# A change to a kernel

A Trainium2 kernel in raw Bass. Each change is traced through the code before it is run; then its result is given, and at the end why.

## The inputs

From the reference program:

~~~python
kernel_name = 'mk_recurrent_d1_jaxref_r4_53a5fc'
~~~

The reference program's inputs, by name, type and shape:

~~~text
L0_attn_x: float32 [1, 2048, 512]
L0_attn_Wq: float32 [512, 2048]
L0_attn_Wk: float32 [512, 2048]
L0_attn_Wv: float32 [512, 2048]
L0_attn_Wz: float32 [512, 2048]
L0_attn_Wa: float32 [512, 16]
L0_attn_Wb: float32 [512, 16]
L0_attn_conv_q_w: float32 [2048, 4]
L0_attn_conv_k_w: float32 [2048, 4]
L0_attn_conv_v_w: float32 [2048, 4]
L0_attn_norm_w: float32 [2048]
L0_attn_Wout: float32 [2048, 512]
L0_ffn_up_weight: float32 [2048, 512]
L0_ffn_down_weight: float32 [512, 2048]
L0_ffn_up_scale: float32 [2048]
L0_ffn_down_scale: float32 [512]
L0_ffn_output_scale: float32 [1]
~~~

## The kernel

This version passes the check below. Parts that the changes do not touch are left out, as marked.

~~~python
import concourse.bass as bass
from concourse import mybir
from collections import namedtuple
from contextlib import ExitStack
def gated_recurrent_block_kernel(
    nc: bass.Bass,
    x: bass.AP,
    wq: bass.AP,
    wk: bass.AP,
    wv: bass.AP,
    wz: bass.AP,
    wa: bass.AP,
# ... lines 13 to 26 left out
    out: bass.AP,
):
    fp32 = mybir.dt.float32
# ... lines 30 to 35 stand in the diff
    HD = wq.shape[1]
    D = P
    H = HD // D
    FH = up_t.shape[1]
    FT = FH // P
    CH = 512
    G = S // CH
    BC = CH // P
    NB = S // P
    LAGS = 4
    HALO = LAGS - 1
    TAPS = 4
    BW = P + LAGS
    AB = 2 * H
    LN_EPS, RMS_EPS, NORM_FLOOR = 1e-5, 1e-6, 1e-24
    SCALE = float(D) ** -0.5
    C_ID, C_SEL, C_HALO, C_BAND, C_PER, C_WIN = 0, P, 2 * P, 3 * P, 3 * P + BW, 3 * P + BW + LAGS
    WIN = 2 * LAGS
    o_scratch = nc.dram_tensor("o_scratch", [HD, S], fp32).ap()
    rq_scratch = nc.dram_tensor("rq_scratch", [G, P + LAGS, BC], fp32).ap()
    def wait(eng, sem, count):
        if isinstance(count, int) and count <= 0:
            return
        eng.wait_ge(sem, count)
    top = ExitStack()
    with top:
        def sb(name, shape, dt=fp32, at=top):
            return at.enter_context(nc.sbuf_tensor(name, shape, dt))
        def sem(name, at=top):
            return at.enter_context(nc.semaphore(name))
        const = sb("const", [P, masks.shape[1]])
        neg_half = sb("neg_half", [P, 2 * NB])
# ... lines 68 to 70 left out
        sq_sum = sb("sq_sum", [P, S])
# ... lines 72 to 74 left out
        o_done, out_sq_done, sq_added = (sem(n) for n in ("o_done", "out_sq_done", "sq_added"))
        nw_sb = sb("nw_sb", [P, H])
        us_sb = sb("us_sb", [P, FT])
        WG = 2
        up_raw = sb("up_raw", [P, 2, KT, WG * P])
        down_raw = sb("down_raw", [P, 2, WG, HID])
        up_in = [sem(f"up_in{i}") for i in range(2)]
        down_in = [sem(f"down_in{i}") for i in range(2)]
        def load_up(sp, i):
            sp.dma_start(up_raw[:, i % 2, :, :],
                         up_t.rearrange("(t p) n -> p t n", p=P)[:, :, i * WG * P:(i + 1) * WG * P]
                         ).then_inc(up_in[i % 2], 16)
        def load_down(sp, i):
# ... lines 88 to 95 stand in the diff
        ident = const[:, C_ID:C_ID + P]
        sel_own = const[:, C_SEL:C_SEL + P]
        sel_next = const[:, C_HALO:C_HALO + P]
        band = const[:, C_BAND:C_BAND + BW]
        period = const[:, C_PER:C_PER + LAGS]
        window = const[:, C_WIN:C_WIN + WIN]
        banks = [top.enter_context(nc.psum_tensor(f"bank{i}", [P, 512], fp32)) for i in range(4)]
# ... lines 103 to 105 left out
        with ExitStack() as att:
            gap_w = sb("gap_w", [P, 24], at=att)
            raw = {n: sb(f"raw_{n}", [P, KT, D], at=att) for n in "qkvz"}
            w_hi = {n: sb(f"whi_{n}", [P, KT, D], f32r, at=att) for n in "qkvz"}
            w_lo = {n: sb(f"wlo_{n}", [P, KT, D], f32r, at=att) for n in "qkvz"}
            cos = sb("cos", [P, S], at=att)
            sin = sb("sin", [P, S], at=att)
            y = {n: sb(f"y_{n}", [P, 2, CH], at=att) for n in "qkv"}
            rot = {"k": sb("rot_k", [P, S], at=att)}
            v_tok = sb("v_tok", [P, NB, D], at=att)
            coef = sb("coef", [P, 2, BC, BW], at=att)
            rot["q"] = sb("rot_q", [P, S + LAGS], at=att)
            u = {n: sb(f"u_{n}", [P, 2, CH + HALO], at=att) for n in "qkv"}
            cw = {n: sb(f"cw_{n}", [P, H * TAPS], at=att) for n in "qkv"}
            gate0 = sb("gate0", [P, NB, H * LAGS], at=att)
            norms = sb("norms", [P, 2, 2 * BC], at=att)
            rnorm = sb("rnorm", [P, 2, 2 * BC], at=att)
            rq_win = sb("rq_win", [P, 2, WIN, BC], at=att)
# ... lines 124 to 127 left out
            swapped = {n: sb(f"swapped_{n}", [P, 2, CH], at=att) for n in "qk"}
            z_act = sb("z_act", [P, 2, CH], at=att)
            out_sq = sb("out_sq", [P, CH], at=att)
            o_buf = sb("o_buf", [P, 2, CH], at=att)
# ... lines 132 to 135 left out
        def w_slice(n, h):
            return w_dram[n].rearrange("(t p) n -> p t n", p=P)[:, :, bass.ds(h * D, D)]
        ffn = ffn_and_output(nc, locals())
        att_sync, att_gpsimd, att_scalar, att_vector, att_tensor = attention(nc, locals())
        ffn_sync, ffn_gpsimd, ffn_scalar, ffn_vector, ffn_tensor = ffn.programs
# ... lines 141 to 158 left out
        def _(pe):
            att_tensor(pe)
            ffn_tensor(pe)
# ... lines 162 to 171 stand in the diff
        env[n] for n in ("const", "neg_half", "x_hi", "x_lo", "sq_sum", "ident", "sel_own", "sel_next", "band",
                         "period", "window", "banks", "pair", "banks2", "halves", "cw", "gate0", "raw", "w_hi",
                         "w_lo", "raw_in", "whi_done", "wlo_done", "w_slice", "nw_sb", "us_sb", "o_scratch",
                         "up_raw", "down_raw", "ones", "ones_set", "o_stored", "o_done", "out_sq_done",
                         "sq_added", "rq_scratch", "ffn"))
    (cos, sin, y, rot, v_tok, coef, u, swapped, norms, rnorm, rq_win, rq_own, gate_k, gates, z_act, out_sq, o_buf,
     carry) = (
        env[n] for n in ("cos", "sin", "y", "rot", "v_tok", "coef", "u", "swapped", "norms", "rnorm", "rq_win",
                         "rq_own", "gate_k", "gates", "z_act", "out_sq", "o_buf", "carry"))
    NC = H * G
    HALF = D // 2
    bank_qv, bank_kz = banks[0], banks[1]
    bank_tqv, bank_tk = banks[2], banks[3]
    HALF_CH = CH // 2
    two = halves[:, :].rearrange("p (a n) -> p a n", a=2)
    out_sums, out_begin, out_spill = two[:, :, 0:HALF_CH], two[:, :, 0:LAGS], two[:, :, HALF_CH:HALF_CH + LAGS]
# ... lines 188 to 190 left out
    homes = (flat(up_raw[:, :, :, :], 4), flat(down_raw[:, :, :, :], 4), flat(v_tok[:, :, :], 3),
# ... lines 192 to 194 left out
    stats = spare[:, 0:6 * NB].rearrange("p (b n) -> p b n", b=NB)
    mean_var = spare[:, 6 * NB:8 * NB].rearrange("p (b n) -> p b n", b=NB)
    rstd = spare[:, 8 * NB:9 * NB]
    AHEAD = BC + 1
    by_act = [b for b in range(NB) if b >= AHEAD and (b - AHEAD) % 2 == 0]
    unused = y["v"]
    ab_raw, ab_hi, ab_lo = raw["z"], w_hi["z"], w_lo["z"]
    ab_t = rot["q"][0:AB, 0:S]
# ... lines 203 to 208 stand in the diff
    HALF_NB = NB // 2
    const_in = sem("const_in")
# ... lines 211 to 240 left out
    silu_done = {n: sem(f"silu_done_{n}") for n in "qkv"}
    tap_done = {n: sem(f"tap_done_{n}") for n in "qkv"}
# ... lines 243 to 249 stand in the diff
    floor_done = sem("floor_done")
    root_done = sem("root_done")
    rnorm_done = sem("rnorm_done")
# ... lines 253 to 259 stand in the diff
    gates_done = sem("gates_done")
    gated = sem("gated")
    coef_done = sem("coef_done")
    out_done = sem("out_done")
    spill_saved = sem("spill_saved")
    out_joined = sem("out_joined")
    z_done = sem("z_done")
# ... lines 267 to 272 stand in the diff
    def back(h, g, k):
        h2, g2 = (h, g - k) if g >= k else (h - 1, g - k + G)
        if isinstance(h2, int) and not 0 <= h2 < H:
            return None
        return h2, g2
# ... lines 278 to 286 left out
    def is_start(h, g):
        return isinstance(h, int) and h == 0 and g == 0
    def is_end(h, g):
        return is_last(h) and g == G - 1
    def is_last(h):
        return isinstance(h, int) and h >= H - 1
    def cols(g):
        return slice(g * CH, (g + 1) * CH)
    def on_sync(sp):
        def load_x(g):
            sp.dma_start(xt[g], x_view[:, g * BC:(g + 1) * BC, :]).then_inc(x_in[BC + g - 1], 16)
        x_view = env["x"].rearrange("(b p) d -> p b d", p=P)
        for b in range(BC):
            sp.dma_start(xt[0][:, b, :], x_view[:, b, :]).then_inc(x_in[b], 16)
            if b == 0:
                sp.dma_start(const[:, :], env["masks"]).then_inc(const_in, 16)
        load_x(1)
        wait(sp, ab_zeroed, 1)
        sp.dma_start(ab_raw[:, :, 0:H], env["wa"].rearrange("(t p) n -> p t n", p=P)).then_inc(ab_in, 16)
        sp.dma_start(ab_raw[:, :, H:AB], env["wb"].rearrange("(t p) n -> p t n", p=P)).then_inc(ab_in, 16)
# ... lines 307 to 311 left out
        for n in "qkv":
            sp.dma_start(cw[n][:, :], env[f"conv_{n}"]).then_inc(small_in, 16)
        sp.dma_start(nw_sb[:, :], env["norm_w"]).then_inc(small_in, 16)
        sp.dma_start(us_sb[:, :], env["up_scale"]).then_inc(small_in, 16)
        sp.dma_start(cos[:, :], env["rope_cos"]).then_inc(tables_in, 16)
        sp.dma_start(sin[:, :], env["rope_sin"]).then_inc(tables_in, 16)
# ... lines 318 to 320 left out
        def store_rq(g1, c):
            wait(sp, root_done, c)
            own = rnorm[:, g1 % 2, 0:BC]
            sp.dma_start(rq_scratch[g1, 0:P, :], own).then_inc(rq_stored, 16)
            sp.dma_start(rq_scratch[g1, P:P + LAGS, 0:BC - 1], own[0:LAGS, 1:BC]).then_inc(rq_stored, 16)
            first = own[0:LAGS, 0:1] if g1 > 0 else rot["q"][0:LAGS, S:S + 1]
            sp.dma_start(rq_scratch[(g1 - 1) % G, P:P + LAGS, BC - 1:BC], first,
                         allow_slow_non_contiguous=True).then_inc(rq_stored, 16)
        def load_rq(g2, c, arrived=rq_in):
            wait(sp, rq_stored, 48 * c)
            runs = bass.AP(tensor=rq_scratch.tensor, offset=rq_scratch[g2].offset,
                           ap=[[LAGS * BC, P // LAGS], [0, LAGS], [1, WIN * BC]])
            sp.dma_start(rq_win[:, g2 % 2, :, :].rearrange("p j b -> p (j b)"), runs).then_inc(arrived, 16)
        def store_o(h3, g3, k):
            wait(sp, o_done, k + 1)
            sp.dma_start(o_scratch[bass.ds(h3 * D, D), cols(g3)], o_buf[:, g3 % 2, :]
# ... lines 337 to 340 left out
        def step(h, g):
            c = h * G + g
            if not is_last(h):
                if g == 0:
                    for n in "qkv":
# ... lines 346 to 373 stand in the diff
        store_o(H - 1, G - 2, NC - 2)
        store_o(H - 1, G - 1, NC - 1)
    def on_gpsimd(pool):
        def root_of_variance(b):
            before = len([i for i in by_act if i < b])
            if b in by_act:
                pool.wait_ge(squares_summed, before + 1)
                nc.gpsimd.tensor_scalar(rstd[:, b:b + 1], mean_var[:, b, 1:2], 1.0 / HID, LN_EPS,
                                        ALU.mult, ALU.add).then_inc(var_eps, 1)
            else:
                pool.wait_ge(moments, b + 1 - before)
                nc.gpsimd.tensor_scalar(rstd[:, b:b + 1], mean_var[:, b, 1:2], LN_EPS, None, ALU.add
# ... lines 386 to 389 left out
        def mean_from_sum(i):
            mean = mean_var[:, by_act[i], 0:1]
            pool.wait_ge(x_summed, i + 1)
            nc.gpsimd.tensor_scalar(mean, mean, -1.0 / HID, None, ALU.mult).then_inc(minus_mean, 1)
# ... lines 394 to 408 left out
        for b in range(BC, NB):
# ... lines 410 to 418 left out
        nc.gpsimd.memset(sq_sum[:, :], 0.0).then_inc(cleared, 1)
# ... lines 420 to 422 left out
        def roots(h1, g1, c):
            wait(pool, norms_done, c)
            pool.sem_inc(norms_seen, 1)
            nc.gpsimd.tensor_scalar(norms[:, g1 % 2, :], norms[:, g1 % 2, :], NORM_FLOOR, None, ALU.max
# ... lines 427 to 429 left out
            nc.gpsimd.tensor_tensor(rnorm[:, g1 % 2, :], norms[:, g1 % 2, :],
                                    neg_half[:, 0:2 * BC], ALU.pow).then_inc(root_done, 1)
        def gate_keys(h1, g1, c):
            wait(pool, root_done, c)
            nc.gpsimd.tensor_tensor(
                gate_k[:, g1, :, :], gate0[:, g1 * BC:(g1 + 1) * BC, bass.ds(h1 * LAGS, LAGS)],
                rnorm[:, g1 % 2, BC:2 * BC][:, :, None].broadcast_to([P, BC, LAGS]),
# ... lines 437 to 444 stand in the diff
                                    ).then_inc(rq_masked, 1)
            wait(pool, rq_masked, k + 1)
            nc.gpsimd.tensor_tensor(rq_own[:, :, :], win[:, 0:LAGS, :], win[:, LAGS:WIN, :], ALU.add
                                    ).then_inc(rq_joined, 1)
            wait(pool, rq_joined, k + 1)
            wait(pool, rnorm_done, k + 1)
# ... lines 451 to 460 stand in the diff
            wait(pool, turned_v, c - 1)
# ... lines 462 to 488 stand in the diff
            nc.scalar.activation(ab_t[:, g * CH:(g + 1) * CH], ab_banks[g % 2][0:AB, :], ACT.Copy
                                 ).then_inc(abt_done, 1)
        def sum_x(i):
# ... lines 492 to 495 left out
            nc.scalar.activation(unused[:, 0, :], xt[b // BC][:, b % BC, :], ACT.Copy,
                                 accum_out=mean_var[:, b, 0:1]).then_inc(x_summed, 1)
        def sum_squares_of_x(i):
# ... lines 499 to 502 left out
            nc.scalar.activation(unused[:, 1, :], xt[b // BC][:, b % BC, :], ACT.Square,
                                 bias=mean_var[:, b, 0:1], accum_out=mean_var[:, b, 1:2]
                                 ).then_inc(squares_summed, 1)
        for b in range(NB):
# ... lines 507 to 531 left out
        def silu_and_tap(n, bank, h, g, c):
            wait(act, proj_done[n], c + 1)
            wait(act, conv_done[n], DVE_TAPS[n] * (c - 1))
            nc.scalar.activation(u[n][:, g % 2, HALO:], bank[:, :], ACT.Silu).then_inc(silu_done[n], 1)
            wait(act, conv_done[n], DVE_TAPS[n] * c)
            wait(act, silu_done[n], 2 * c + 1)
            if n == "v":
                wait(act, last_tap_added, 16 * (c - 1))
# ... lines 540 to 546 stand in the diff
            else:
                nc.scalar.activation(u[n][:, 0, 0:HALO], rot["q"][:, S:S + HALO], ACT.Copy
                                     ).then_inc(silu_done[n], 1)
            nc.scalar.activation(y[n][:, g % 2, :], u[n][:, g % 2, 0:CH], ACT.Copy,
# ... lines 551 to 555 left out
        silu_and_tap("q", bank_qv, 0, 0, 0)
# ... lines 557 to 561 left out
        def copy_v(g1, c):
            wait(act, turned_v, c)
            wait(act, out_done, c - 3)
            nc.scalar.activation(v_tok[:, g1 * BC:(g1 + 1) * BC, :],
                                 bank_tqv[:, :].rearrange("p (b d) -> p b d", b=BC),
                                 ACT.Copy).then_inc(v_tok_done, 1)
        def save_spill(g3, c):
            wait(act, out_done, c - 2)
# ... lines 570 to 602 stand in the diff
            if g == 3 and not is_last(h):
                split_hi("k", h + 1, c)
                split_hi("v", h + 1, c)
            elif g == 3:
                for n in "qkvz":
# ... lines 608 to 613 stand in the diff
                copy_v(at[1], c)
            if is_start(h, g - 1):
# ... lines 616 to 619 left out
            if at := back(h, g, 3):
                save_spill(at[1], c)
# ... lines 622 to 649 stand in the diff
            if b < BC:
                dve.wait_ge(x_in[b], 16)
# ... lines 652 to 656 left out
        def normalize(b):
            part = xt[b // BC][:, b % BC, :]
            dve.wait_ge(rstd_done, b + 1)
            nc.vector.tensor_scalar(part, part, mean_var[:, b, 0:1], rstd[:, b:b + 1],
                                    ALU.add if b in by_act else ALU.subtract, ALU.mult
# ... lines 662 to 667 left out
        for b in range(NB + 4):
# ... lines 669 to 671 left out
            if b < NB and b not in by_act:
                moments_of(b)
            if b != BC and 1 <= b < NB + 1:
# ... lines 675 to 677 left out
        def conv_tap(n, i, h, g, c):
            if i == 1:
                wait(dve, tap_done[n], c + 1)
            else:
                wait(dve, conv_done[n], DVE_TAPS[n] * c + i - 1)
            nc.vector.scalar_tensor_tensor(
                y[n][:, g % 2, :], u[n][:, g % 2, i:i + CH], cw[n][:, bass.ds(h * TAPS + i, 1)],
                y[n][:, g % 2, :], ALU.mult, ALU.add).then_inc(conv_done[n], 1)
        def join_out(g3, c):
            wait(dve, spill_saved, c - 2)
            nc.vector.tensor_tensor(out_begin, out_begin, carry[:, 2 * g3:2 * g3 + 2, :], ALU.add
                                    ).then_inc(out_joined, 1)
# ... lines 690 to 693 left out
        def rope(n, i, g, c):
            to, sw = rot[n][:, cols(g)], swapped[n][:, g % 2, :]
            if i == 0:
                wait(dve, conv_done[n], 3 * c + 3)
                wait(dve, scores_done, c - 3)
                op = nc.vector.tensor_tensor(to, y[n][:, g % 2, :], cos[:, cols(g)], ALU.mult)
            elif i == 1:
                wait(dve, swap_in[n][g % 2], 32 * (c // 2 + 1) if isinstance(c, int) else
                     c * 16 + (32 if g % 2 == 0 else 16))
                op = nc.vector.tensor_tensor(sw, sw, sin[:, cols(g)], ALU.mult)
            else:
# ... lines 705 to 713 stand in the diff
                scores.rearrange("p b (a r) -> p b a r", r=LAGS),
                gates[:, :, None, :].broadcast_to([P, BC, BW // LAGS, LAGS]),
                ALU.mult).then_inc(gated, 1)
        def mask_band(g2, k):
            w = coef[:, g2 % 2, :, :]
            wait(dve, gated, k + 1)
            nc.vector.tensor_tensor(w, w, band[:, None, :].broadcast_to([P, BC, BW]), ALU.mult
                                    ).then_inc(coef_done, 1)
        def make_o(h3, g3, k):
            wait(dve, out_joined, k + 1)
            wait(dve, z_done, k + 1)
            wait(dve, o_stored[g3 % 2], 16 * (k // 2) if isinstance(k, int) else 8 * k - (8 if g3 % 2 else 0))
            nc.vector.scalar_tensor_tensor(
                o_buf[:, g3 % 2, :].rearrange("p (a n) -> p a n", a=2), out_sums,
                nw_sb[:, bass.ds(h3, 1)], z_act[:, g3 % 2, :].rearrange("p (a n) -> p a n", a=2),
                ALU.mult, ALU.mult).then_inc(o_done, 1)
        def step(h, g):
# ... lines 731 to 734 left out
            if is_start(h, g):
                dve.wait_ge(ab_turned, 1)
                nc.vector.tensor_copy(ab, bank_ab.rearrange("p (b n) -> p b n", b=NB)).then_inc(ab_done, 1)
                nc.vector.memset(bx[:, NB, :, :], 0.0).then_inc(bx_done, 1)
                dve.wait_ge(ab_done, 1)
                dve.wait_ge(const_in, 16)
                for r in range(LAGS):
                    nc.vector.tensor_scalar(bx[:, 0:NB, :, r], ab[:, :, H:AB], period[:, r:r + 1], None, ALU.mult
                                            ).then_inc(bx_done, 1)
            if is_start(h, g - 1):
                for i in range(2):
                    blocks = slice(i * HALF_NB, (i + 1) * HALF_NB)
                    dve.wait_ge(picked, i + 1)
                    nc.vector.tensor_tensor(
                        gate0[:, blocks, :].rearrange("p b (h r) -> p b h r", h=H),
# ... lines 750 to 755 stand in the diff
            rope("k", 0, g, c)
            if g == 3 and not is_last(h):
                split_lo("q", h + 1)
            conv_tap("v", 1, h, g, c)
# ... lines 760 to 770 stand in the diff
            if is_start(h, g - 1):
                for i in range(2):
                    part = gate0[:, i * HALF_NB:(i + 1) * HALF_NB, :]
# ... lines 774 to 791 stand in the diff
        gate_scores(G - 1, NC - 1)
        mask_band(G - 1, NC - 1)
        join_out(G - 2, NC + 1)
        make_o(H - 1, G - 2, NC - 2)
        ffn.split_hidden(0, 2)
        join_out(G - 1, NC + 2)
        make_o(H - 1, G - 1, NC - 1)
        ffn.split_hidden(0, 3)
    def on_tensor(pe):
        def turn_x(b):
            pe.wait_ge(normed, b + 1)
            wait(pe, lo_done, b - 3)
            for t in range(KT):
                last = nc.tensor.transpose(turn_banks[b % 4][:, t * P:(t + 1) * P],
                                           xt[b // BC][:, b % BC, t * P:(t + 1) * P], ident)
            last.then_inc(turned_x, 1)
        TERMS = 3 * KT
        def project_ab(g, terms=range(TERMS)):
# ... lines 810 to 813 left out
            for i in terms:
                w, part = ((ab_hi, x_hi), (ab_lo, x_hi), (ab_hi, x_lo))[i // KT]
                last = nc.tensor.matmul(ab_banks[g % 2], w[:, i % KT, :], part[:, i % KT, cols(g)],
                                        start=(i == 0), stop=(i == TERMS - 1))
            if terms[-1] == TERMS - 1:
                last.then_inc(ab_proj, 1)
        def project(n, bank, h, g, c, terms=range(TERMS)):
            if terms[0] == 0:
                wait(pe, wlo_done[n], h + 1)
            for i in terms:
                w, part = ((w_hi, x_hi), (w_lo, x_hi), (w_hi, x_lo))[i // KT]
                last = nc.tensor.matmul(bank[:, :], w[n][:, i % KT, :], part[:, i % KT, cols(g)],
                                        start=(i == 0), stop=(i == TERMS - 1))
            if terms[-1] == TERMS - 1:
                last.then_inc(proj_done[n], 1)
        pe.wait_ge(const_in, 16)
        def first_q(terms):
# ... lines 831 to 837 left out
            for i in terms:
                w, part = ((w_hi, x_hi), (w_lo, x_hi), (w_hi, x_lo))[i // KT]
                last = nc.tensor.matmul(bank_qv[:, :], w["q"][:, i % KT, :], part[:, i % KT, cols(0)],
                                        start=(i == 0), stop=(i == TERMS - 1))
            if terms[-1] == TERMS - 1:
                last.then_inc(proj_done["q"], 1)
        early, late = range(TERMS // 2), range(TERMS // 2, TERMS)
        for b in range(NB):
# ... lines 846 to 854 left out
            elif b in (BC + 9, BC + 10):
                project_ab(2, early if b == BC + 9 else late)
# ... lines 857 to 863 stand in the diff
                wait(pe, last_tap_added, 16 * c)
            for b in range(BC):
                last = nc.tensor.transpose(bank_tqv[:, b * P:(b + 1) * P],
                                           y["v"][:, g1 % 2, b * P:(b + 1) * P], ident)
            last.then_inc(turned_v, 1)
        def sum_values(g3, c):
            wait(pe, coef_done, c - 2)
            wait(pe, v_tok_done, c - 2)
            wait(pe, o_done, c - 3)
            wait(pe, out_sq_done, c - 3)
            for b in range(BC):
                at = b % 2 * P
                last = nc.tensor.matmul(two[:, b // 2, at:at + BW], v_tok[:, g3 * BC + b, :],
# ... lines 877 to 891 stand in the diff
            wait(pe, rope_done["k"], 3 * (k + 1))
            wait(pe, gated, k)
            for b in range(BC):
                at = (g2 * BC + b) * P
                last = nc.tensor.matmul(scores[:, b, :], rot["k"][:, at:at + P], rot["q"][:, at:at + BW],
                                        start=True, stop=True)
            last.then_inc(scores_done, 1)
# ... lines 899 to 906 stand in the diff
            if is_start(h, g - 1):
                pe.wait_ge(bx_done, LAGS + 1)
                for i in range(2):
                    own = bx[:, i * HALF_NB:(i + 1) * HALF_NB, :, :].rearrange("p b h r -> p (b h r)")
                    after = bx[:, i * HALF_NB + 1:(i + 1) * HALF_NB + 1, :, :].rearrange(
                        "p b h r -> p (b h r)")
                    nc.tensor.matmul(pick_banks[i], sel_own, own, start=True, stop=False)
# ... lines 914 to 919 left out
            project("v", bank_qv, h, g, c)
            if is_start(h, g):
                pe.wait_ge(abt_done, G)
                for b in range(NB):
# ... lines 924 to 929 stand in the diff
            if at1:
                turn_v(at1[1], c)
            if at3:
                sum_values(at3[1], c)
# ... lines 934 to 948 stand in the diff
        score(G - 1, NC - 1)
        sum_values(G - 2, NC + 1)
        ffn.up(0, 3)
        sum_values(G - 1, NC + 2)
        pe.wait_ge(z_done, NC)
        pe.wait_ge(v_tok_done, NC)
        pe.wait_ge(gated, NC)
    return on_sync, on_gpsimd, on_scalar, on_vector, on_tensor
def ffn_and_output(nc, env):
    (fp32, f32r, ALU, ACT, P, S, HID, KT, H, D, HD, FT, CH, G, BC, NB, RMS_EPS, sb, sem, wait) = (
        env[n] for n in ("fp32", "f32r", "ALU", "ACT", "P", "S", "HID", "KT", "H", "D", "HD", "FT", "CH", "G",
                         "BC", "NB", "RMS_EPS", "sb", "sem", "wait"))
    sp, pool, act, dve, pe = nc.sync, nc.gpsimd, nc.scalar, nc.vector, nc.tensor
    (neg_half, x_hi, x_lo, us_sb, banks, pair, banks2, o_scratch, WG, up_raw, down_raw, up_in,
     down_in, load_up, load_down, o_stored, o_done, out_sq_done, sq_added, ones_set) = (
        env[n] for n in ("neg_half", "x_hi", "x_lo", "us_sb", "banks", "pair", "banks2",
                         "o_scratch", "WG", "up_raw", "down_raw", "up_in", "down_in", "load_up", "load_down",
                         "o_stored", "o_done", "out_sq_done", "sq_added", "ones_set"))
    g_scratch = nc.dram_tensor("g_scratch", [S, HID], fp32).ap().rearrange("(b p) d -> p b d", p=P)
    x_view = env["x"].rearrange("(b p) d -> p b d", p=P)
# ... lines 969 to 975 stand in the diff
    hid_hi = sb("hid_hi", [P, HS, CH], f32r)
    hid_lo = sb("hid_lo", [P, HS, CH], f32r)
    relu = sb("relu", [P, 2, CH])
    scale_row = sb("scale_row", [P, HID])
# ... lines 980 to 986 stand in the diff
    wo_raw = sb("wo_raw", [P, KT, HID])
    o_raw = sb("o_raw", [P, WR, CH])
# ... lines 989 to 992 left out
    assert H == G * KT and HID == CH
    def wo_tile(part, a, t):
        return part[:, t, bass.ds(a * CH, CH)]
    o_hi, o_lo, y_out = hid_hi, hid_lo, g_buf
    x_res = up_raw[:, :, :, :].rearrange("p a t n -> p (a t n)").rearrange("p (b d) -> p b d", b=BC)
    g_res = down_raw[:, :, :, :].rearrange("p a t n -> p (a t n)").rearrange("p (b d) -> p b d", b=BC)
    bank_sq = banks2[1]
    up_first = (banks[3][:, :], banks[1][:, :])
    acc = [bank[:, :] for bank in banks]
# ... lines 1002 to 1021 left out
    sq_total = sem("sq_total")
# ... lines 1023 to 1030 left out
    def is_first(n):
        return isinstance(n, int) and n == 0
# ... lines 1033 to 1037 left out
    def out_chunks(eng, chunk):
        second, first = acc_sets[1], acc_sets[0]
        chunk(0, first, None)
        with eng.Fori(0, G // 2 - 1) as m:
            chunk(2 * m + 1, second, first)
# ... lines 1043 to 1053 left out
    def down_signs(i):
        act.wait_ge(down_in[i % 2], 16 * (i // 2 + 1))
        nc.scalar.activation(down_group(i), down_raw[:, i % 2, :, :],
                             ACT.Sign).then_inc(down_signed, 1)
# ... lines 1058 to 1072 left out
    def split_hidden(n, j):
        i = n * FT + j
        wait(dve, hid_hi_done, i + 1)
        wait(dve, down_done, i - HS + 1)
        nc.vector.tensor_tensor(hid_lo[:, j % HS, :], relu[:, j % 2, :],
                                hid_hi[:, j % HS, :].bitcast(fp32), ALU.subtract
                                ).then_inc(hid_lo_done, 1)
    def up(n, j):
        i = n * FT + j
        if is_first(n):
            wait(pe, up_signed, j // WG + 1)
        wait(pe, relu_done, i - 1)
        for k in range(2 * KT):
            part, t = (x_hi, x_lo)[k // KT], k % KT
            last = nc.tensor.matmul(up_bank(n, j), up_group(j // WG)[:, t, j % WG * P:(j % WG + 1) * P],
                                    part[:, t, bass.ds(n * CH, CH)],
                                    start=(k == 0), stop=(k == 2 * KT - 1))
        last.then_inc(up_done, 1)
    def down(n, j):
        if is_first(n):
            wait(pe, down_signed, j // WG + 1)
        wait(pe, hid_lo_done, n * FT + j + 1)
        for b in range(BC):
            if j == 0:
                wait(pe, acc_read, (n - 1) * BC + b + 1)
            for part in (hid_hi, hid_lo):
                last = nc.tensor.matmul(acc_of(n)[b], part[:, j % HS, b * P:(b + 1) * P],
                                        down_group(j // WG)[:, j % WG, :], start=(j == 0 and part is hid_hi),
                                        stop=(j == FT - 1 and part is hid_lo))
        last.then_inc(down_done, 1)
    def on_sync(sp):
# ... lines 1104 to 1119 left out
        def out_chunk(n):
            for h in range(H):
# ... lines 1122 to 1129 left out
                if h == H // 2 + 4:
                    if is_first(n):
                        wait(sp, up_signed, FT // WG)
                        wait(sp, down_signed, FT // WG)
# ... lines 1134 to 1136 left out
        sp.dma_start(scale_row[:, :], env["down_scale"].partition_broadcast(P)).then_inc(scale_in, 16)
        sp.dma_start(out_scale[:, :], env["output_scale"].partition_broadcast(P)).then_inc(scale_in, 16)
        for i in range(4, FT // WG):
            load_weights(i)
        sp.wait_ge(sq_added, 16 * H * G)
# ... lines 1142 to 1153 left out
        sp.wait_ge(y_stored, 16 * NB)
    def on_gpsimd(pool):
        pool.wait_ge(mean_done, 1)
        nc.gpsimd.tensor_tensor(rms[:, :], mean_sq[:, :], neg_half[:, 0:NB], ALU.pow).then_inc(rms_done, 1)
# ... lines 1158 to 1162 left out
        def silu_g(n, blocks=range(BC)):
# ... lines 1164 to 1191 left out
    def on_vector(dve):
# ... lines 1193 to 1197 left out
        def read_acc(n, blocks=range(BC)):
            wait(dve, down_done, (n + 1) * FT)
            wait(dve, g_stored, 16 * n)
            for b in blocks:
                nc.vector.tensor_tensor(g_buf[:, b, :], acc_of(n)[b], scale_row[:, :], ALU.mult
                                        ).then_inc(acc_read, 1)
        def finish(n, b, sums, last=False):
            if last:
# ... lines 1206 to 1215 left out
            if last and b < BC - 1:
                return
            wait(dve, acc_read, (G + n) * BC + b + 1)
            if last:
                dve.wait_ge(y_done, NB - 1)
            nc.vector.tensor_tensor(y_out[:, b, :], y_out[:, b, :], x_res[:, b, :], ALU.add
# ... lines 1222 to 1240 left out
        for j in range(HS, FT):
            split_hidden(0, j)
            if j == HS:
# ... lines 1244 to 1251 stand in the diff
        dve.wait_ge(scaled, 1)
        def ffn_chunk(n):
            for j in range(FT):
                split_hidden(n, j)
# ... lines 1256 to 1263 left out
        for b in range(BC):
            finish(G - 1, b, acc_sets[(G - 1) % 2], last=True)
    def on_tensor(pe):
        def ffn_chunk(n):
            for j in range(FT):
                if j + 1 < FT:
                    up(n, j + 1)
                elif not (isinstance(n, int) and n == G - 1):
                    up(n + 1, 0)
                down(n, j)
        def project(h, b, sums):
            for k, (part, w) in enumerate(((o_hi, x_hi), (o_lo, x_hi), (o_hi, x_lo))):
                last = nc.tensor.matmul(sums[b], part[:, h % HS, b * P:(b + 1) * P],
                                        wo_tile(w, h // KT, h % KT),
                                        start=(h == 0 and k == 0), stop=(h == H - 1 and k == 2))
            return last
        def out_chunk(n, sums, sums_before):
            is_final = isinstance(n, int) and n == G - 1
            for h in range(H - 2 if is_final else H):
# ... lines 1283 to 1285 left out
                for b in range(BC):
# ... lines 1287 to 1290 left out
                    last = project(h, b, sums)
                last.then_inc(proj_used, 1)
            if is_final:
                for b, h in ((0, H - 2), (1, H - 2), (0, H - 1), (1, H - 1),
                             (2, H - 2), (2, H - 1), (3, H - 2), (3, H - 1)):
                    wait(pe, o_lo_done, n * H + h + 1)
                    last = project(h, b, sums)
                    if h == H - 1:
                        last.then_inc(last_done, 1)
        for j in range(FT):
            if j + 1 >= HS:
                if j + 1 < FT:
                    up(0, j + 1)
                else:
                    pe.wait_ge(out_sq_done, H * G)
                    up(1, 0)
            down(0, j)
            if j == SQ_AT:
# ... lines 1309 to 1315 stand in the diff
        ffn_chunk(G - 1)
        out_chunks(pe, out_chunk)
    return Ffn(up, down, up_signs, down_signs, hidden, split_hidden, load_weights,
               (on_sync, on_gpsimd, on_scalar, on_vector, on_tensor))
def shape_constants(seq, head, lags):
    import numpy as np
    p = np.arange(128)
    own = p[:, None] - p[None, :]
    after = own + 128
    band = np.arange(128 + lags)[None, :] - p[:, None]
    masks = np.concatenate([
        np.eye(128),
        (own >= 0) & (own < lags),
# ... lines 1329 to 1375 left out
~~~

## The check

Each version is built for the chip and then run in the instruction-level simulator with its race detector on. The run must end, and the outputs must be finite and agree with the reference within bounds. A version can fail by a data race, a semaphore race, a deadlock, NaN or inf, wrong values, a read of memory that it has not written, or a refusal by the build. The simulator fills memory that was never written with NaN and refuses most reads of bytes that still belong to an earlier tile. The race detector takes semaphore waits and drains, with what follows from them, as order. Queue order serves between TensorE's matmuls and transposes, except in the row-tile case below; on another engine it does not order a compute instruction's write after an earlier compute instruction's read, whatever the distance. It also counts as data races, when nothing orders them, two engines on one PSUM bank and 32-partition quadrant, reads included; two matmuls from different row tiles of one tiling mode into one bank and quadrant; and two Pool instructions in which different Q7 cores both read or both write the same 16 partitions, the cores being counted from each operand's start partition. A wait on an engine's compute instruction covers its earlier compute instructions. Most reads of SBUF or PSUM bytes last written under another tensor's name are refused, padding included.

## Change 1, to the kernel above

~~~diff
--- before.py
+++ after.py
@@ -30,6 +30,7 @@
     f32r = mybir.dt.float32r
     ALU = mybir.AluOpType
     ACT = mybir.ActivationFunctionType
+    AxisListType = mybir.AxisListType
     P = 128
     S, HID = x.shape
     KT = HID // P
@@ -88,8 +89,8 @@
             sp.dma_start(down_raw[:, i % 2, :, :],
                          down_t.rearrange("(j p) n -> p j n", p=P)[:, i * WG:(i + 1) * WG, :]
                          ).then_inc(down_in[i % 2], 16)
-        def sum_squares(bank):
-            for b in range(NB):
+        def sum_squares(bank, blocks):
+            for b in blocks:
                 last = nc.tensor.matmul(bank[:, 2 * b:2 * b + 2], sq_sum[:, b * P:(b + 1) * P],
                                         ones[:, :], start=True, stop=True)
             return last
@@ -162,10 +163,10 @@
 Ffn = namedtuple("Ffn", "up down up_signs down_signs hidden split_hidden load_weights programs")
 def attention(nc, env):
     (fp32, f32r, ALU, ACT, P, S, HID, KT, H, D, CH, G, BC, NB, LAGS, HALO, TAPS, BW, AB, SCALE, LN_EPS,
-     NORM_FLOOR, WIN, WG, sem, wait) = (
+     NORM_FLOOR, WIN, WG, AxisListType, sem, wait) = (
         env[n] for n in ("fp32", "f32r", "ALU", "ACT", "P", "S", "HID", "KT", "H", "D", "CH", "G", "BC", "NB",
                          "LAGS", "HALO", "TAPS", "BW", "AB", "SCALE", "LN_EPS", "NORM_FLOOR", "WIN", "WG",
-                         "sem", "wait"))
+                         "AxisListType", "sem", "wait"))
     (const, neg_half, x_hi, x_lo, sq_sum, ident, sel_own, sel_next, band, period, window, banks, pair, banks2, halves,
      cw, gate0, raw, w_hi, w_lo, raw_in, whi_done, wlo_done, w_slice, nw_sb, us_sb, o_scratch, up_raw, down_raw,
      ones, ones_set, o_stored, o_done, out_sq_done, sq_added, rq_scratch, ffn) = (
@@ -203,6 +204,7 @@
     ab = out_sq[:, :].rearrange("p (b n) -> p b n", b=NB)
     bx = flat(v_tok[:, :, :], 3)[:, 0:(NB + 1) * H * LAGS].rearrange(
         "p (b h r) -> p b h r", b=NB + 1, h=H)
+    late_sq = [swapped["q"][:, i, :] for i in range(2)]
     turn_banks = (banks[2][:, :], banks[3][:, :], pair[:, 0:CH], pair[:, CH:2 * CH])
     ab_banks = (banks2[0], banks2[1])
     bank_ab, pick_banks = pair[:, 0:CH], (pair[:, CH:2 * CH], banks2[0])
@@ -243,7 +245,11 @@
     conv_done = {n: sem(f"conv_done_{n}") for n in "qkv"}
     rope_done = {n: sem(f"rope_done_{n}") for n in "qk"}
     swap_in = {n: [sem(f"swap_in_{n}{i}") for i in range(2)] for n in "qk"}
-    turned_qk = sem("turned_qk")
+    squares_done = sem("squares_done")
+    fold_asked = sem("fold_asked")
+    folded = sem("folded")
+    folded_last = sem("folded_last")
+    turned_f = sem("turned_f")
     turned_v = sem("turned_v")
     norms_done = sem("norms_done")
     v_tok_done = sem("v_tok_done")
@@ -253,7 +259,7 @@
     norms_seen = sem("norms_seen")
     rq_stored = sem("rq_stored")
     rq_in = sem("rq_in")
-    rq_last_in = sem("rq_last_in")
+    rq_late_in = [sem(f"rq_late_in{i}") for i in range(2)]
     rq_masked = sem("rq_masked")
     rq_joined = sem("rq_joined")
     scores_done = sem("scores_done")
@@ -267,6 +273,7 @@
     sq_asked = sem("sq_asked")
     DVE_TAPS = {"q": 3, "k": 3, "v": 2}
     last_tap = down_raw[:, 1, :, :]
+    fold, other = down_raw[:, 0, 0, :], down_raw[:, 0, 1, :]
     last_tap_made = sem("last_tap_made")
     last_tap_asked = sem("last_tap_asked")
     last_tap_added = sem("last_tap_added")
@@ -346,28 +353,30 @@
                         load_weights(n, h + 1)
                 if g == 2:
                     load_weights("z", h + 1)
-            if at := back(h, g, 1):
-                store_rq(at[1], c)
             for n in "qk":
                 wait(sp, conv_done[n], 3 * c + 3)
                 wait(sp, rope_done[n], 3 * (c - 1))
                 for to, frm in ((0, HALF), (HALF, 0)):
                     sp.dma_start(swapped[n][to:to + HALF, g % 2, :], y[n][frm:frm + HALF, g % 2, :]
                                  ).then_inc(swap_in[n][g % 2], 16)
+            if at := back(h, g, 1):
+                store_rq(at[1], c)
             if at := back(h, g, 2):
                 load_rq(at[1], c)
             if at := back(h, g, 3):
                 store_o(at[0], at[1], c - 3)
         for i in range(2):
             env["load_up"](sp, i)
-        env["load_down"](sp, 0)
         sp.wait_ge(cleared, 6)
         schedule(sp, step)
+        sp.wait_ge(turned_f, NC)
+        env["load_down"](sp, 0)
+        store_rq(G - 1, NC)
+        load_rq(G - 2, NC, rq_late_in[0])
+        sp.wait_ge(rq_joined, NC - 2)
+        load_rq(G - 1, NC, rq_late_in[1])
         sp.wait_ge(last_tap_added, 16 * (NC - 1))
         env["load_down"](sp, 1)
-        store_rq(G - 1, NC)
-        load_rq(G - 2, NC)
-        load_rq(G - 1, NC, rq_last_in)
         store_o(H - 1, G - 3, NC - 3)
         ffn.load_weights(2)
         ffn.load_weights(3)
@@ -437,8 +446,8 @@
                 ALU.mult).then_inc(rnorm_done, 1)
         def make_gates(g2, k):
             win = rq_win[:, g2 % 2, :, :]
-            if isinstance(k, int) and k == NC - 1:
-                pool.wait_ge(rq_last_in, 16)
+            if isinstance(k, int) and k >= NC - 2:
+                pool.wait_ge(rq_late_in[k - NC + 2], 16)
             else:
                 wait(pool, rq_in, 16 * (k + 1))
             nc.gpsimd.tensor_tensor(win, win, window[:, :, None].broadcast_to([P, WIN, BC]), ALU.mult
@@ -451,10 +460,10 @@
             wait(pool, gated, k)
             nc.gpsimd.tensor_tensor(gates[:, :, :], rq_own[:, :, :].rearrange("p r b -> p b r"),
                                     gate_k[:, g2, :, :], ALU.mult).then_inc(gates_done, 1)
-        def add_squares(g, k):
+        def add_squares(g, k, squares=out_sq[:, :]):
             wait(pool, out_sq_done, k + 1)
             pool.sem_inc(sq_asked, 1)
-            nc.gpsimd.dma_start(sq_sum[:, cols(g)], out_sq[:, :], accum_op=ALU.add).then_inc(sq_added, 16)
+            nc.gpsimd.dma_start(sq_sum[:, cols(g)], squares, accum_op=ALU.add).then_inc(sq_added, 16)
         def add_last_tap(g1, c):
             wait(pool, last_tap_made, c)
             wait(pool, conv_done["v"], 2 * c)
@@ -462,27 +471,34 @@
             pool.sem_inc(last_tap_asked, 1)
             nc.gpsimd.dma_start(y["v"][:, g1 % 2, :], last_tap[:, g1 % 2, :], accum_op=ALU.add
                                 ).then_inc(last_tap_added, 16)
+        def fold_squares(c):
+            wait(pool, squares_done, c)
+            pool.sem_inc(fold_asked, 1)
+            nc.gpsimd.dma_start(fold, other, accum_op=ALU.add).then_inc(folded, 16)
         def step(h, g):
             c = h * G + g
             if at := back(h, g, 1):
+                fold_squares(c)
                 add_last_tap(at[1], c)
+            if at := back(h, g, 3):
+                make_gates(at[1], c - 3)
+            if at := back(h, g, 4):
+                add_squares(at[1], c - 4)
             if at := back(h, g, 1):
                 roots(at[0], at[1], c)
                 if is_start(h, g - 1):
                     pool.wait_ge(gate_done, 2)
                 gate_keys(at[0], at[1], c)
-            if at := back(h, g, 2):
-                make_gates(at[1], c - 2)
-            if at := back(h, g, 4):
-                add_squares(at[1], c - 4)
         schedule(pool, step)
         roots(H - 1, G - 1, NC)
         gate_keys(H - 1, G - 1, NC)
+        make_gates(G - 3, NC - 3)
         add_squares(0, NC - 4)
         make_gates(G - 2, NC - 2)
         make_gates(G - 1, NC - 1)
-        for g in (1, 2, 3):
-            add_squares(g, NC - 4 + g)
+        add_squares(1, NC - 3)
+        add_squares(2, NC - 2, late_sq[0])
+        add_squares(3, NC - 1, late_sq[1])
     def on_scalar(act):
         def ab_out(g):
             act.wait_ge(ab_proj, g + 1)
@@ -540,7 +556,6 @@
                 wait(act, turned_v, c - 1)
             else:
                 wait(act, rope_done[n], 3 * (c - 1))
-                wait(act, turned_qk, c - 1)
             if g < G - 1:
                 nc.scalar.activation(u[n][:, (g + 1) % 2, 0:HALO], bank[:, CH - HALO:CH], ACT.Silu
                                      ).then_inc(silu_done[n], 1)
@@ -570,33 +585,33 @@
             wait(act, out_joined, c - 3)
             nc.scalar.activation(carry[:, 2 * g3 + 1:2 * g3 + 3, :], out_spill, ACT.Copy
                                  ).then_inc(spill_saved, 1)
-        def square_out(k):
+        def square_out(k, to=None):
             wait(act, o_done, k + 1)
-            wait(act, sq_added, 16 * k)
-            nc.scalar.activation(out_sq[:, :].rearrange("p (a n) -> p a n", a=2), out_sums, ACT.Square
+            if to is None:
+                wait(act, sq_added, 16 * k)
+                to = out_sq[:, :]
+            nc.scalar.activation(to.rearrange("p (a n) -> p a n", a=2), out_sums, ACT.Square
                                  ).then_inc(out_sq_done, 1)
-        def square_qk(g1, c):
-            wait(act, turned_qk, c)
-            wait(act, rnorm_done, c - 2)
-            for i, bank in enumerate((bank_tqv, bank_tk)):
-                for b in range(BC):
-                    block_of = bank[:, b * P:(b + 1) * P]
-                    last = nc.scalar.activation(block_of, block_of, ACT.Square,
-                                                accum_out=norms[:, g1 % 2, i * BC + b:i * BC + b + 1])
-            last.then_inc(norms_done, 1)
+        def squares(n, g, c):
+            own, far = (slice(0, HALF), slice(HALF, D)) if n == "q" else (slice(HALF, D), slice(0, HALF))
+            wait(act, conv_done[n], 3 * c + 3)
+            wait(act, turned_f, c)
+            nc.scalar.activation(fold[own, :], y[n][own, g % 2, :], ACT.Square)
+            last = nc.scalar.activation(other[own, :], y[n][far, g % 2, :], ACT.Square)
+            if n == "k":
+                last.then_inc(squares_done, 1)
         def silu_z(g2, k, bank):
             wait(act, proj_done["z"], k + 1)
             wait(act, o_done, k - 1)
             nc.scalar.activation(z_act[:, g2 % 2, :], bank[:, :], ACT.Silu).then_inc(z_done, 1)
         def step(h, g):
             c = h * G + g
-            if at := back(h, g, 1):
-                square_qk(at[1], c)
             if not is_start(h, g):
                 silu_and_tap("q", bank_qv, h, g, c)
                 silu_and_tap("k", bank_kz, h, g, c)
             if g == 3 and not is_last(h):
                 split_hi("q", h + 1, c)
+            squares("q", g, c)
             if back(h, g, 4):
                 square_out(c - 4)
             silu_and_tap("v", bank_qv, h, g, c)
@@ -608,6 +623,7 @@
                     act.wait_ge(wlo_done[n], H)
                 ffn.up_signs(0)
                 ffn.up_signs(1)
+            squares("k", g, c)
             if at := back(h, g, 2):
                 silu_z(at[1], c - 2, bank_kz)
             if at := back(h, g, 1):
@@ -622,28 +638,27 @@
             if g == 1 and not (isinstance(h, int) and h == 0):
                 split_hi("z", h, c - 2)
         schedule(act, step)
-        square_qk(G - 1, NC)
         square_out(NC - 4)
         silu_z(G - 2, NC - 2, bank_kz)
         copy_v(G - 1, NC)
-        save_spill(G - 3, NC)
-        silu_z(G - 1, NC - 1, bank_qv)
-        ffn.down_signs(0)
         for n in "qk":
             act.wait_ge(rope_done[n], 3 * NC)
         ffn.hidden(0, 0)
-        ffn.down_signs(1)
+        save_spill(G - 3, NC)
+        silu_z(G - 1, NC - 1, bank_qv)
         square_out(NC - 3)
         ffn.hidden(0, 1)
+        ffn.down_signs(0)
         save_spill(G - 2, NC + 1)
         ffn.hidden(0, 2)
-        square_out(NC - 2)
+        square_out(NC - 2, late_sq[0])
+        ffn.down_signs(1)
+        save_spill(G - 1, NC + 2)
         ffn.hidden(0, 3)
-        save_spill(G - 1, NC + 2)
         act.wait_ge(o_done, NC)
         ffn.up_signs(2)
         ffn.down_signs(2)
-        square_out(NC - 1)
+        square_out(NC - 1, late_sq[1])
     def on_vector(dve):
         def moments_of(b):
             i = b - len([a for a in by_act if a < b])
@@ -705,9 +720,15 @@
                 wait(dve, rope_done[n], 3 * c + 2)
                 op = nc.vector.tensor_tensor(to, to, sw, ALU.add)
             op.then_inc(rope_done[n], 1)
+        def sum_fold(g1, c):
+            wait(dve, turned_f, c)
+            wait(dve, root_done, c - 2)
+            nc.vector.tensor_reduce(norms[:, g1 % 2, :].rearrange("p (n b) -> p b n", b=BC),
+                                    bank_tk[:, :].rearrange("p (b n d) -> p b n d", b=BC, n=2),
+                                    AxisListType.X, ALU.add).then_inc(norms_done, 1)
         def gate_scores(g2, k):
             wait(dve, scores_done, k + 1)
-            wait(dve, out_done, k)
+            wait(dve, out_done, k - 1)
             wait(dve, gates_done, k + 1)
             nc.vector.tensor_tensor(
                 coef[:, g2 % 2, :, :].rearrange("p b (a r) -> p b a r", r=LAGS),
@@ -750,6 +771,12 @@
                         pick_banks[i].rearrange("p (b h r) -> p b h r", b=HALF_NB, h=H),
                         ab[:, blocks, 0:H][:, :, :, None].broadcast_to([P, HALF_NB, H, LAGS]),
                         ALU.mult).then_inc(prod_done, 1)
+            if at := back(h, g, 3):
+                gate_scores(at[1], c - 3)
+            if at := back(h, g, 1):
+                sum_fold(at[1], c)
+            if at := back(h, g, 3):
+                mask_band(at[1], c - 3)
             if is_start(h, g):
                 dve.wait_ge(tables_in, 32)
             rope("q", 0, g, c)
@@ -760,11 +787,11 @@
             conv_tap("v", 2, h, g, c)
             if is_end(h, g):
                 conv_tap("v", 3, h, g, c)
+                dve.wait_ge(squares_done, NC)
+                nc.vector.tensor_tensor(fold, fold, other, ALU.add).then_inc(folded_last, 1)
             if g == 3 and not is_last(h):
                 split_lo("k", h + 1)
                 split_lo("v", h + 1)
-            if at := back(h, g, 3):
-                join_out(at[1], c)
             for i in (1, 2):
                 rope("q", i, g, c)
                 rope("k", i, g, c)
@@ -774,18 +801,18 @@
                     dve.wait_ge(tanh_done, i + 1)
                     nc.vector.tensor_scalar(part, part, 1.0, 0.5 * SCALE, ALU.add, ALU.mult
                                             ).then_inc(gate_done, 1)
-            if at := back(h, g, 2):
-                gate_scores(at[1], c - 2)
             if at := back(h, g, 3):
+                join_out(at[1], c)
                 make_o(at[0], at[1], c - 3)
             if g == 1 and not (isinstance(h, int) and h == 0):
                 split_lo("z", h)
-            if at := back(h, g, 2):
-                mask_band(at[1], c - 2)
         schedule(dve, step)
+        sum_fold(G - 1, NC)
+        gate_scores(G - 3, NC - 3)
+        mask_band(G - 3, NC - 3)
+        ffn.split_hidden(0, 0)
         join_out(G - 3, NC)
         make_o(H - 1, G - 3, NC - 3)
-        ffn.split_hidden(0, 0)
         gate_scores(G - 2, NC - 2)
         mask_band(G - 2, NC - 2)
         ffn.split_hidden(0, 1)
@@ -857,7 +884,7 @@
         project_ab(3)
         pe.wait_ge(cleared, 6)
         def turn_v(g1, c):
-            wait(pe, norms_done, c)
+            wait(pe, v_tok_done, c - 1)
             if isinstance(c, int) and c == NC:
                 pe.wait_ge(conv_done["v"], 2 * NC + 1)
             else:
@@ -877,15 +904,15 @@
                                         coef[:, g3 % 2, b, :], start=(b % 2 == 0),
                                         stop=(b % 2 == 1), skip_group_check=True)
             last.then_inc(out_done, 1)
-        def turn_qk(g1, c):
-            wait(pe, v_tok_done, c - 1)
+        def turn_fold(c):
             wait(pe, norms_done, c - 1)
-            for n, bank in (("q", bank_tqv), ("k", bank_tk)):
-                wait(pe, conv_done[n], 3 * c)
-                for b in range(BC):
-                    last = nc.tensor.transpose(bank[:, b * P:(b + 1) * P],
-                                               y[n][:, g1 % 2, b * P:(b + 1) * P], ident)
-            last.then_inc(turned_qk, 1)
+            if isinstance(c, int) and c == NC:
+                pe.wait_ge(folded_last, 1)
+            else:
+                wait(pe, folded, 16 * c)
+            for b in range(BC):
+                last = nc.tensor.transpose(bank_tk[:, b * P:(b + 1) * P], fold[:, b * P:(b + 1) * P], ident)
+            last.then_inc(turned_f, 1)
         def score(g2, k):
             ahead = 1 if g2 < G - 1 else 0
             wait(pe, rope_done["q"], 3 * (k + 1 + ahead))
@@ -899,8 +926,6 @@
         def step(h, g):
             c = h * G + g
             at1, at2, at3 = (back(h, g, k) for k in (1, 2, 3))
-            if at1:
-                turn_qk(at1[1], c)
             if not is_start(h, g):
                 wait(pe, silu_done["v"], 2 * c)
                 project("q", bank_qv, h, g, c)
@@ -924,6 +949,8 @@
                     last = nc.tensor.transpose(bank_ab[:, b * AB:(b + 1) * AB], ab_t[:, b * P:(b + 1) * P],
                                                ident[0:AB, 0:AB])
                 last.then_inc(ab_turned, 1)
+            if at1:
+                turn_fold(c)
             if at2:
                 wait(pe, silu_done["k"], 2 * c + 2)
                 project("z", bank_kz, at2[0], at2[1], c - 2)
@@ -934,15 +961,16 @@
             if at2:
                 score(at2[1], c - 2)
         schedule(pe, step)
-        turn_qk(G - 1, NC)
         wait(pe, z_done, NC - 2)
         project("z", bank_kz, H - 1, G - 2, NC - 2)
+        turn_fold(NC)
         turn_v(G - 1, NC)
         wait(pe, silu_done["v"], 2 * NC)
         project("z", bank_qv, H - 1, G - 1, NC - 1)
+        pe.wait_ge(norms_done, NC)
+        ffn.up(0, 0)
+        score(G - 2, NC - 2)
         sum_values(G - 3, NC)
-        score(G - 2, NC - 2)
-        ffn.up(0, 0)
         pe.wait_ge(z_done, NC - 1)
         ffn.up(0, 1)
         ffn.up(0, 2)
@@ -969,7 +997,7 @@
     out_view = env["out"].rearrange("(b p) d -> p b d", p=P)
     WR = 4
     HS = 4
-    SQ_AT = 10
+    SQ_AT, SQ_PART = 8, 4
     gap_f = sb("gap_f", [P, 24])
     up_sign_a = sb("up_sign_a", [P, 2, KT, WG * P], f32r)
     down_sign_a = sb("down_sign_a", [P, 2, WG, HID], f32r)
@@ -980,7 +1008,7 @@
     out_scale = sb("out_scale", [P, 1])
     mean_sq = sb("mean_sq", [P, NB])
     rms = sb("rms", [P, NB])
-    gap_s = sb("gap_s", [P, 2 * CH - HID - 1 - 2 * NB])
+    gap_s = sb("gap_s", [P, 2 * CH - HID - 8 - 2 * NB])
     up_sign_b = sb("up_sign_b", [P, FT // WG - 2, KT, WG * P], f32r)
     down_sign_b = sb("down_sign_b", [P, FT // WG - 2, WG, HID], f32r)
     g_buf = sb("g_buf", [P, BC, HID])
@@ -1244,8 +1272,8 @@
                 dve.wait_ge(scale_in, 32)
                 nc.vector.tensor_scalar(scale_row[:, :], scale_row[:, :], out_scale[:, 0:1], None, ALU.mult
                                         ).then_inc(scaled, 1)
-            if j == SQ_AT + 1:
-                dve.wait_ge(sq_total, 1)
+            if j == SQ_AT + NB // SQ_PART:
+                dve.wait_ge(sq_total, NB // SQ_PART)
                 nc.vector.tensor_scalar(
                     mean_sq[:, :], bank_sq[:, 0:2 * NB].rearrange("p (b r) -> p b r", r=2)[:, :, 0],
                     1.0 / HD, RMS_EPS, ALU.mult, ALU.add).then_inc(mean_done, 1)
@@ -1309,7 +1337,9 @@
                 pe.wait_ge(ones_set, 1)
                 pe.wait_ge(out_sq_done, H * G)
                 pe.wait_ge(sq_added, 16 * H * G)
-                env["sum_squares"](bank_sq).then_inc(sq_total, 1)
+            if 0 <= j - SQ_AT < NB // SQ_PART:
+                first = (j - SQ_AT) * SQ_PART
+                env["sum_squares"](bank_sq, range(first, first + SQ_PART)).then_inc(sq_total, 1)
         pe.wait_ge(mean_done, 1)
         with pe.Fori(1, G - 1) as n:
             ffn_chunk(n)
~~~

### Trace

1. The hunks, in order.
- `AxisListType` is added and passed on.
- `sum_squares` takes a block range.
- `late_sq` names two halves of `swapped["q"]`.
- Semaphores `squares_done`, `fold_asked`, `folded`, `folded_last`, `turned_f` and `rq_late_in[2]` replace `turned_qk` and `rq_last_in`.
- `fold` and `other` are quarters of `down_raw`, slot 0.
- SP: swaps precede `store_rq`; `load_down(0)` moves to the tail, with two separate last window loads.
- Pool: `fold_squares` is added, and `make_gates` goes from lag 2 to lag 3.
- ACT: `squares` replaces `square_qk`, with a new tail order.
- DVE: `sum_fold` is added, `gate_scores` and `mask_band` move to lag 3, and the tail changes.
- PE: `turn_fold` replaces `turn_qk`, with a new tail.
- FFN: the sum of squares runs in four parts, and `gap_s` is 7 floats smaller.

2. Sizes: `up_t` slices and `HID == CH` give HID 512, KT 4. NB is 4G. With G = 4, H = 16 and NC = 64.

3. Is the arithmetic the same? For q, `fold[0:64]` gets y[0:64] squared and `other[0:64]` gets y[64:128] squared. For k the own half is 64:128, with `other[64:128]` from y[0:64]. After the addition, a transposed block has 64 q columns and then 64 k columns. `"p (b n d)"` with n=2 sums each group, and the output view `"p (n b) -> p b n"` places q in 0:4 and k in 4:8, which are the columns `store_rq` and `gate_keys` read. The norms agree.

4. Legality. `sum_fold` has one PSUM input and reduces along the free axis, which the Trainium skill's VectorE page allows. `squares` reads partitions 64:128 and writes 0:64 on ACT, both quadrant starts. The accumulating DMA is on Pool, as the skill's DMA page requires. The argument order of `tensor_reduce` is a builder matter that no printed line settles.

5. Who wrote `down_raw` slot 0 before? `homes` puts an x chunk there. The first `squares("q", 0, 0)` waits `conv_done["q"]` at 3, which follows the normalizing on DVE. It also follows step 0's k projection, queued after `turn_x` of that chunk's blocks, because the k tap that precedes it needs `proj_done`; the exact prologue lines are left out, but conv taps stand after the x loop. The old `load_down(0)` from the prologue is removed, so no weight is overwritten by `fold`.

6. Does one fold round exclude the next? At c=1: ACT raises `squares_done` to 1, Pool waits for 1 and issues the DMA, PE waits `folded` 16, transposes and raises `turned_f` to 1; ACT's chunk 1 squares wait `turned_f` 1. At c=63 the counts are 63, 1008 and 63. At the last, DVE adds after `squares_done` 64, raising `folded_last`, and PE takes that branch. Only one DMA on `folded` is ever in flight.

7. Can `y` be overwritten while ACT still reads it for squares? Chunk c writes the slot of chunk c-2. Step c-1 already made ACT wait `turned_f` c-1, which follows `squares_done` c-1, covering chunk c-2. The swap DMAs are covered by `rope_done` 3(c-1). Losing `turned_qk` costs nothing.

8. PSUM `bank_tk`: PE waits `norms_done` c-1 before the next transposes; DVE reads after `turned_f` c. `bank_tqv` now carries only v, and `turn_v` waits `v_tok_done` c-1. `up(0, 0)` uses `banks[3]`, and `pe.wait_ge(norms_done, NC)` stands before it.

9. `norms` and `rnorm`. `sum_fold` waits `root_done` c-2, so Pool has finished that slot. `roots(c)` writes the `rnorm` slot whose store ran at c-2. In step c `make_gates(c-3)` precedes it and waits `rq_in` 16(c-2), the load issued after `rq_stored` 48(c-1). At c=3 that is `rq_in` 16 after 96. Closed.

10. Window slots. `load_rq` at c reuses the slot of k=c-4; it follows `root_done` c, behind `make_gates(c-3)` in Pool's program with its waits. In the tail k=62 reuses k=60, done in step 63; k=63 reuses k=61, and `sp.wait_ge(rq_joined, NC - 2)` is 62, exactly k=61 joined. `rq_late_in[k - NC + 2]` gives indices 0 and 1.

11. `coef`: `gate_scores(k)` waits `out_done` k-1, meaning values through k-2 are read, the same slot. At lag 3, `sum_values(c-3)` waits `coef_done` c-2, made in DVE step c. `score(c-2)` waits `gated` c-2, also that step.

12. Is there a cycle? Pool step c issues the fold first, then gates, then `add_squares(c-4)`, which needs ACT's `square_out` after `squares("q", c)`, which needs `turned_f` c, which needs the already issued fold. `roots(c)` then needs `sum_fold`, behind `gate_scores(c-3)`, whose `gates_done` c-2 came earlier in the same Pool step. DVE rope needs SP swaps, now ahead of `store_rq`. Nothing closes a ring.

13. Tail: PE turns the last fold, projects z, waits norms 64, then `up(0, 0)`. ACT reaches `hidden(0, 0)` after `copy_v` and ropes. DVE does `sum_fold`, gates 61, `split_hidden(0, 0)`, then `join_out`, whose `save_spill` follows `hidden(0, 0)` on ACT. `down_signs(1)` follows `square_out(62)`; `make_o(62)` needs stores through 60, and `make_o(63)` needs store 61, issued before `load_weights(2)`. `load_weights(3)` therefore blocks nobody in a ring.

14. `late_sq`: ACT waited `rope_done` 3·NC for q before writing. Pool adds from the two halves after `out_sq_done` 63 and 64; the visible SP line `sp.wait_ge(sq_added, 16 * H * G)` precedes the output-phase work. The FFN loads after it are left out. Square 61 still waits `sq_added` 16·61 for `out_sq`.

15. FFN sums: parts at j=8..11 each raise `sq_total`; DVE waits 4 after j=12, and PE's j=11 does not need that mean. `up_bank` is left out; PE waits `mean_done` after the loop. With 32-byte padding the shorter `gap_s` puts scale row, scalars and gap at 512+8+16+16+472 = 1024 floats, so `up_sign_b` begins on `y`. `up_signs(2)` follows `o_done` NC, which implies all y and v reads ended.

16. Weighing: no fault follows from the printed lines. The riskiest access is ACT rewriting `fold` and `other` under PE and the DMA, closed by `wait(act, turned_f, c)`. The residue is hidden FFN banks and the overlay. The forecast is a pass.

Verdict before the run: it passes the check (chance of passing: 77 in 100).

### Result

The version passed the check. It also gave the right result on a Trainium2 chip.

## Why change 1 passed

A near version failed with a data race:

~~~text
RaceCondition: Single-core race (core 0)
WRITE(rq_win) without proper synchronization with prior op READ(rq_win) which is Pool instruction #620, but this WRITE is only synchronized with Pool instructions through #617. The current op is SDMA packets on HWDGE queue of SP (qSPDynamicHW) engines 0,1,2,3,4,5,6,7,8,9,10,11,12,13,14,15 (#656 on engine 0).
Prior Instruction I-1314 :  PL TensorTensor wait:S[rq_masked]>=62 out=[dt.float32@rq_own_set:[[16, 128], [1, 16]]] in=[dt.float32@rq_win_set+32:[[64, 128], [1, 16]], dt.float32@rq_win_set+48:[[64, 128], [1, 16]]] op=AluOpType.add  update:S[rq_joined]++1
[cut]
~~~

From that version to this one:

~~~diff
--- before.py
+++ after.py
@@ -374,4 +374,5 @@
         store_rq(G - 1, NC)
         load_rq(G - 2, NC, rq_late_in[0])
+        sp.wait_ge(rq_joined, NC - 2)
         load_rq(G - 1, NC, rq_late_in[1])
         sp.wait_ge(last_tap_added, 16 * (NC - 1))
~~~

The place most exposed is slot 1 of `rq_win` in the tail. Every window load follows `store_rq`, which waits `root_done`. Inside the loop Pool runs `make_gates(c-3)` before `roots(c)`, so `root_done` c covers every window read through k=c-3, and the load for k=c-2 replaces k=c-4.

In the tail the order turns round: `roots(H - 1, G - 1, NC)` and `gate_keys` run before `make_gates(G - 3, NC - 3)`. So `root_done` 64 covers reads only through k=60. That is enough for `load_rq(G - 2, NC, rq_late_in[0])`, slot 0, but not for `load_rq(G - 1, NC, rq_late_in[1])`, which overwrites k=61 in slot 1. `sp.wait_ge(rq_joined, NC - 2)` supplies 62, so joins k=0 to 61 are done.

The near version lacks only that line. Its message names the pair: the Pool add with `wait:S[rq_masked]>=62`, k=61, reading `rq_win_set+32`, the start of slot 1 (8·4 floats), against SP's DMA write. Pool order is known only through #617, likely the `pow` that raises `root_done`; the add is #620.

Before the change `make_gates(61)` preceded the last `roots`, so `root_done` sufficed. The deciding rule, from the check and message, is that a write after another engine's read needs a wait covering that read. The near version on a chip: not run.

The trace in hindsight. Step 10 decided it: it finds k=63 reusing k=61 and "62, exactly k=61 joined", which is the missing wait of the near version. Recounted and right are 1008, 96 after 48·2, 496 for `o_stored` behind step 13, and 1024 floats in step 15.

Step 5 rests on left-out prologue lines for the order of the x transposes against the first squares. Step 8 rests on a left-out `up_bank`, step 14 on left-out FFN loads, and step 15 on an assumed 32-byte padding and overlay. The pass settles for the simulator that these raise no fault, and that the build takes the `tensor_reduce` form left open in step 4. The right result on a chip agrees.

To carry over. When a consumer is moved to a later lag, recheck in the drained tail whether the semaphore that guarded its double buffer still counts past the read; here `root_done` covered `make_gates` in the loop but not after the last `roots`.
